# Reworked bookkeeping of the scatter-add ring on the Pool queue, with the final-block values loaded before the expert loops

A Trainium2 kernel in raw Bass, reviewed for correctness before it was run.

## The reference

~~~python
import numpy as np
import jax
import jax.numpy as jnp
def _softmax(x, axis=-1):
    return jax.nn.softmax(x, axis=axis)
def _gelu(x):
    return jax.nn.gelu(x, approximate=True)
def _silu(x):
    return jax.nn.silu(x)
def _sigmoid(x):
    return jax.nn.sigmoid(x)
def _layernorm(x, axis=-1, eps=1e-05):
    m = jnp.mean(x, axis=axis, keepdims=True)
    v = jnp.var(x, axis=axis, keepdims=True)
    return (x - m) / jnp.sqrt(v + eps)
def _scatter_add(tgt, idx, src, axis=0):
    return tgt.at[idx].add(src)
def _segment_sum(src, seg, n):
    return jax.ops.segment_sum(src, seg, n)
kernel_name = 'mk_flamingo_gated_d1_seqx_r4_dd8f09'
def setup_inputs(seed: int=0):
    np.random.seed(seed)
    _w = jnp.asarray
    def _rec_inputs():
        import jax
        import jax.numpy as jnp
        _rk = jax.random.key(seed)
        x = 7.22e-05 + 1 * jax.random.normal(jax.random.fold_in(_rk, 1), (8, 256, 256), jnp.float32)
        _lenS = 256 - jax.random.randint(jax.random.fold_in(_rk, 7), (8,), 0, max(1, 256 // 4) + 1, jnp.int32)
        _lenS2 = 120 - jax.random.randint(jax.random.fold_in(_rk, 8), (8,), 0, max(1, 120 // 4) + 1, jnp.int32)
        _ctx_1024P = jax.random.normal(jax.random.fold_in(_rk, 11), (8, 16, 256), jnp.float32)
        _ctx_1024c = jax.random.dirichlet(jax.random.fold_in(_rk, 511), 0.3 * jnp.ones((16,), jnp.float32), (8, 120))
        _ctx_1024t = jnp.einsum('bsk,bkd->bsd', _ctx_1024c, _ctx_1024P)
        _ctx_1024t = _ctx_1024t * jax.lax.rsqrt(jnp.mean(jnp.square(_ctx_1024t)) + 1e-12) * 0.953939
        ctx_1024 = 4.13588e-05 + 0.999923 * (_ctx_1024t + 0.3 * jax.random.normal(jax.random.fold_in(_rk, 611), (8, 120, 256), jnp.float32))
        _g = jax.random.normal(jax.random.fold_in(_rk, 9001), (2, 1), jnp.float32)
        _g = jnp.sign(_g) * jnp.maximum(jnp.abs(_g), 1.0) + (_g == 0) * 1.0
        g_xattn = _g[0]
        g_ffn = _g[1]
        return (x, ctx_1024, g_xattn, g_ffn)
    x, ctx_1024, g_xattn, g_ffn = _rec_inputs()
    def _L0_xattn_setup():
        import jax, jax.numpy as jnp
        import numpy as np
        Q_HEADS, KV_HEADS, DIMS = (16, 4, 256)
        HEAD_DIM = DIMS // Q_HEADS
        GROUPS = Q_HEADS // KV_HEADS
        ROPE_BASE = 10000.0
        def rope(x):
            s, d = (x.shape[-2], x.shape[-1])
            inv_freq = 1.0 / ROPE_BASE ** (jnp.arange(0, d, 2, dtype=jnp.float32) / d)
            ang = jnp.arange(s, dtype=jnp.float32)[:, None] * inv_freq[None, :]
            cos, sin = (jnp.cos(ang), jnp.sin(ang))
            x1, x2 = (x[..., 0::2], x[..., 1::2])
            out = jnp.stack([x1 * cos - x2 * sin, x1 * sin + x2 * cos], axis=-1)
            return out.reshape(x.shape).astype(x.dtype)
        key = jax.random.key(seed)
        k1, k2, k3, k4, k5, k6 = jax.random.split(key, 6)
        B, S, E = (4, 512, 256)
        q = jax.random.normal(k1, (B, S, E), dtype=jnp.float32)
        kv = jax.random.normal(k2, (B, S, E), dtype=jnp.float32)
        sc = 1.0 / np.sqrt(E)
        Wq = jax.random.normal(k3, (E, Q_HEADS, HEAD_DIM), dtype=jnp.float32) * sc
        Wk = jax.random.normal(k4, (E, KV_HEADS, HEAD_DIM), dtype=jnp.float32) * sc
        Wv = jax.random.normal(k5, (E, KV_HEADS, HEAD_DIM), dtype=jnp.float32) * sc
        Wo = jax.random.normal(k6, (HEAD_DIM, E), dtype=jnp.float32) / np.sqrt(HEAD_DIM)
        return {'q': q, 'kv': kv, 'Wq': Wq, 'Wk': Wk, 'Wv': Wv, 'Wo': Wo}
    _L0_xattn_all = _L0_xattn_setup()
    _L0_xattn_in = {k: v for k, v in _L0_xattn_all.items() if k in ('Wq', 'Wk', 'Wv', 'Wo')}
    del _L0_xattn_all
    def _L0_ffn_setup():
        import jax, jax.numpy as jnp
        import numpy as np
        TOP_K = 2
        key = jax.random.key(seed)
        k1, k2, k3, k4 = jax.random.split(key, 4)
        B, S, H, I, E = (2, 512, 256, 1024, 8)
        return {'hidden_states': jax.random.normal(k1, (B, S, H), jnp.float32), 'gate_w': jax.random.normal(k2, (E, H), jnp.float32) * 0.02, 'gate_up_proj': jax.random.normal(k3, (E, 2 * I, H), jnp.float32) * 0.02, 'down_proj': jax.random.normal(k4, (E, H, I), jnp.float32) * 0.02}
    _L0_ffn_all = _L0_ffn_setup()
    _L0_ffn_in = {k: v for k, v in _L0_ffn_all.items() if k in ('gate_w', 'gate_up_proj', 'down_proj')}
    del _L0_ffn_all
    return {'x': x, 'ctx_1024': ctx_1024, 'g_xattn': g_xattn, 'g_ffn': g_ffn, 'L0_xattn_Wq': _L0_xattn_in['Wq'], 'L0_xattn_Wk': _L0_xattn_in['Wk'], 'L0_xattn_Wv': _L0_xattn_in['Wv'], 'L0_xattn_Wo': _L0_xattn_in['Wo'], 'L0_ffn_gate_w': _L0_ffn_in['gate_w'], 'L0_ffn_gate_up_proj': _L0_ffn_in['gate_up_proj'], 'L0_ffn_down_proj': _L0_ffn_in['down_proj']}
def reference(x, ctx_1024, g_xattn, g_ffn, L0_xattn_Wq, L0_xattn_Wk, L0_xattn_Wv, L0_xattn_Wo, L0_ffn_gate_w, L0_ffn_gate_up_proj, L0_ffn_down_proj):
    import jax
    import jax.numpy as jnp
    def _L0_xattn_ref(q, kv, Wq, Wk, Wv, Wo):
        import jax, jax.numpy as jnp
        import numpy as np
        Q_HEADS, KV_HEADS, DIMS = (16, 4, 256)
        HEAD_DIM = DIMS // Q_HEADS
        GROUPS = Q_HEADS // KV_HEADS
        ROPE_BASE = 10000.0
        def rope(x):
            s, d = (x.shape[-2], x.shape[-1])
            inv_freq = 1.0 / ROPE_BASE ** (jnp.arange(0, d, 2, dtype=jnp.float32) / d)
            ang = jnp.arange(s, dtype=jnp.float32)[:, None] * inv_freq[None, :]
            cos, sin = (jnp.cos(ang), jnp.sin(ang))
            x1, x2 = (x[..., 0::2], x[..., 1::2])
            out = jnp.stack([x1 * cos - x2 * sin, x1 * sin + x2 * cos], axis=-1)
            return out.reshape(x.shape).astype(x.dtype)
        B, S, E = q.shape
        qh = jnp.einsum('bse,ehd->bshd', q, Wq)
        kh = jnp.einsum('bse,ehd->bshd', kv, Wk)
        vh = jnp.einsum('bse,ehd->bshd', kv, Wv)
        qh = qh.reshape(B, S, KV_HEADS, GROUPS, HEAD_DIM).transpose(0, 3, 2, 1, 4)
        kh = kh.transpose(0, 2, 1, 3)
        vh = vh.transpose(0, 2, 1, 3)
        qh = rope(qh)
        kh = rope(kh)
        scores = jnp.einsum('bghsd,bhad->bhsa', qh, kh)
        attn = jax.nn.softmax(scores / HEAD_DIM ** 0.5, axis=-1)
        out = jnp.einsum('bhsa,bhad->bhsd', attn, vh)
        out = out.mean(axis=1)
        return out @ Wo
    def _L0_ffn_ref(hidden_states, gate_w, gate_up_proj, down_proj):
        import jax, jax.numpy as jnp
        import numpy as np
        TOP_K = 2
        B, S, H = hidden_states.shape
        E = gate_w.shape[0]
        x = hidden_states.reshape(-1, H)
        T = x.shape[0]
        probs = jax.nn.softmax(x @ gate_w.T, axis=-1)
        w, idx = jax.lax.top_k(probs, TOP_K)
        w = w / jnp.sum(w, axis=-1, keepdims=True)
        combine = jnp.zeros((T, E), x.dtype).at[jnp.arange(T)[:, None], idx].add(w)
        def step(acc, inputs):
            gup, dn, ce = inputs
            g, u = jnp.split(x @ gup.T, 2, axis=-1)
            acc = acc + ce[:, None] * (jax.nn.silu(g) * u @ dn.T)
            return (acc, None)
        out, _ = jax.lax.scan(step, jnp.zeros_like(x), (gate_up_proj, down_proj, combine.T))
        return out.reshape(B, S, H)
    x = x + jnp.tanh(g_xattn[0]) * _L0_xattn_ref(_layernorm(x, axis=-1), ctx_1024, L0_xattn_Wq, L0_xattn_Wk, L0_xattn_Wv, L0_xattn_Wo)
    x = x + jnp.tanh(g_ffn[0]) * _L0_ffn_ref(_layernorm(x, axis=-1), L0_ffn_gate_w, L0_ffn_gate_up_proj, L0_ffn_down_proj)
    return x
_drawn_inputs = setup_inputs
def setup_inputs(seed=0):
    import zlib
    import numpy as np
    out = dict(_drawn_inputs(seed))
    spreads = {}
    factors = {'L0_ffn_gate_w': 8.211}
    for name, (base, spread) in spreads.items():
        noise = np.random.default_rng([zlib.crc32(name.encode()), seed]).standard_normal(out[name].shape)
        drawn = base * np.exp(spread * noise) if base else spread * noise
        out[name] = jnp.asarray(drawn.astype(out[name].dtype))
    for name, factor in factors.items():
        out[name] = (out[name] * factor).astype(out[name].dtype)
    return out
~~~

## The kernel before

This version passed the check below.

Parts that the change does not touch are left out, as marked.

~~~python
from contextlib import ExitStack
import numpy as np
import concourse.bass as bass
from concourse import mybir
F32 = mybir.dt.float32
F32R = mybir.dt.float32r
BF16 = mybir.dt.bfloat16
I32 = mybir.dt.int32
U32 = mybir.dt.uint32
ALU = mybir.AluOpType
ACT = mybir.ActivationFunctionType
AX = mybir.AxisListType
P = 128
B, S, D = 8, 256, 256
A = 120
KVH, GROUPS, HD = 4, 4, 16
E, I = 8, 1024
T = B * S
NT = T // P
TB = S // P
KC = D // P
HR = 2 * HD
EPS = 1e-5
NBLK = (2 * T + E * (P - 1)) // P
NCOL = NBLK + 5
FULL = 2 * T // P
PAIRS = (FULL - 1) // 2
HALF = I // 2
JH = HALF // P
GU = KC * 2 * I
DN = (I // P) * D
RING = 4
CODES = 8 * (E - 2) + 7
PIECE = GU // 2
CHUNK = 512
assert DN == PIECE
CAP = T + P
SLOTS = E * CAP // P
BEGINS = SLOTS + 2
META = E
XW = D + E + 2
RSTD, SHIFT = E, E + 1
KEEP = 16
SETS = ((0, 1), (2, 3), (4, 5), (6,), (7,))
KEYS = ((0, 1), (1, 4), (4, 8))
SET_OF = {b: g for g, s in enumerate(SETS) for b in s}
ENDS = {s[-1]: g for g, s in enumerate(SETS)}
NS = len(SETS)
PAIR = KVH // 2
RANK_AT = KVH * A
QUAD = P // KVH
assert HD + E <= QUAD and A < P
INV_AT = D + E
PICKS = 2 * TB
DEPTH = 4
BY_POOL = 2
WOG_AT = 160
CONSTS = {}
# ... lines 59 to 67 left out
NCONST = _const_columns()
NKV = 2 * KC * P + KC * KVH * HD + KC * E + 2
NWQ = KC * GROUPS * P
def build_program(nc, x_d, xT_d, ctx_d, kvw_d, wq_d, wo_d, woT_d, gu_d, dn_d, const_d, out_d):
    rows_d = nc.dram_tensor("rows_scratch", (T + P, XW), F32, kind="Internal").ap()
    ctx = ExitStack()
    with ctx:
        def sb(name, shape, dt=F32):
            return ctx.enter_context(nc.sbuf_tensor(name, shape, dt))
        def sem(name):
            return ctx.enter_context(nc.semaphore(name))
# ... lines 79 to 188 left out
        misc = ctx.enter_context(nc.psum_tensor("misc", [P, 512], F32))
        qbank = ctx.enter_context(nc.psum_tensor("qbank", [P, 512], F32))
        sc = ctx.enter_context(nc.psum_tensor("sc", [P, TB, 512], F32))
        pT = ctx.enter_context(nc.psum_tensor("pT", [P, TB, 512], F32))
        att = ctx.enter_context(nc.psum_tensor("att", [P, TB, 512], F32))
# ... lines 194 to 225 left out
        hits_ready, last_hits, upto_ready, inverted, token_at_ready, rows_out, rows_filler, out_init, zero_out = (
            sem(n) for n in ("hits_ready", "last_hits", "upto_ready", "inverted", "token_at_ready", "rows_out", "rows_filler",
                             "out_init", "zero_out"))
        rows_tabled, tab_psum, tables_ready, all_landed = (
            sem(n) for n in ("rows_tabled", "tab_psum", "tables_ready", "all_landed"))
        loads_ended = sem("loads_ended")
        w_in = [sem(f"w_in{p}") for p in range(3)]
        w_hi, w_lo, w_lo_first = sem("w_hi"), sem("w_lo"), sem("w_lo_first")
        x_loaded = [sem(f"x_loaded{p}") for p in range(2)]
        weights_kept, index_kept, index_settled, y_added, y_free = (
            sem(n) for n in ("weights_kept", "index_kept", "index_settled", "y_added", "y_free"))
        den_made, weight_made = sem("den_made"), sem("weight_made")
        x_staged, xT_made, xT_hi, xT_split = (sem(n) for n in ("x_staged", "xT_made", "xT_hi", "xT_split"))
# ... lines 239 to 241 left out
        def gu_part(where, part, col, n):
            flat = gu[:, :, :, :].rearrange("p s q n -> p (s q n)")
            return flat[:, bass.ds(where * (2 * GU) + (part * GU + col), n)]
        def dn_part(where, part, col, n):
            flat = dn[:, :, :, :].rearrange("p s q n -> p (s q n)")
            return flat[:, bass.ds(where * (2 * DN) + (part * DN + col), n)]
        def piece_of(where, part, p):
            return gu_part(where, part, p * PIECE, PIECE) if p < 2 else dn_part(where, part, 0, DN)
# ... lines 250 to 256 left out
        SPAN = 2 * S
        EARLY_CONST = CONSTS["before"][0]
# ... lines 259 to 264 left out
        def _(sp):
# ... lines 266 to 312 left out
            sp.wait_ge(loads_ended, 1)
        @block.gpsimd
        def _(pool):
            nc.gpsimd.memset(ones[:, :], 1.0).then_inc(fills, 1)
            nc.gpsimd.memset(ones_bf[:, :], 1.0).then_inc(fills, 1)
            nc.gpsimd.memset(expo[:, :], -0.5).then_inc(fills, 1)
            nc.gpsimd.memset(v[:, :, :, :], 0.0).then_inc(fills, 1)
            nc.gpsimd.memset(kbd[:, 0:4, :, :], 0.0).then_inc(fills, 1)
            nc.gpsimd.memset(kbd[:, 4:8, :, :], 0.0).then_inc(fills, 1)
            nc.gpsimd.memset(gc_quad[:, :, :], 0.0).then_inc(fills, 1)
            nc.gpsimd.memset(spread[:, :, :, :], 1.0).then_inc(fills, 1)
            pool.sem_inc(y_free, RING)
            pool.wait_ge(fills, 8)
            def split_low(e, p):
                pool.wait_ge(w_hi, 3 * e + (p + 1))
                where = e & 1
                nc.gpsimd.tensor_tensor(piece_of(where, 1, p), wraw[:, p * PIECE:(p + 1) * PIECE],
                                        piece_of(where, 0, p), ALU.subtract).then_inc(w_lo, 1)
            def split_low_first(p):
                pool.wait_ge(w_hi, p + 1)
                for n in range(PIECE // CHUNK):
                    nc.gpsimd.tensor_tensor(chunk_of(1, p, n), wraw[:, p * PIECE + n * CHUNK:p * PIECE + (n + 1) * CHUNK],
                                            chunk_of(0, p, n), ALU.subtract).then_inc(w_lo_first, 1)
            n_step = [0]
            def power(var, b, n, out, sig):
                tmp = vareps[:, n_step[0] % 4, 0:TB * n]
                n_step[0] += 1
                nc.gpsimd.tensor_scalar(tmp, var[:, TB * b:TB * (b + n), 1], EPS, None, ALU.add).then_inc(pool_step, 1)
                pool.wait_ge(pool_step, n_step[0])
                nc.gpsimd.tensor_tensor(out, tmp, expo[:, 0:1].broadcast_to([P, TB * n]), ALU.pow).then_inc(sig, n)
            def score_scale(b, n):
                pool.wait_ge(moments1, TB * (b + n))
                power(mv, b, n, rs[:, TB * b:TB * (b + n)], rs_ready)
            def second_norm(g):
# ... lines 347 to 352 left out
                n_step[0] += 1
                nc.gpsimd.tensor_tensor(tmp, mv2[:, TB * a:TB * (a + n), 0], rstd, ALU.mult).then_inc(pool_step, 1)
                pool.wait_ge(pool_step, n_step[0])
                nc.gpsimd.tensor_scalar(x[:, TB * a:TB * (a + n), D + SHIFT], tmp, -1.0, None, ALU.mult)\
                  .then_inc(rstd2_ready, n)
            def rstd_alone(g):
# ... lines 359 to 362 left out
            def share_out(g):
# ... lines 364 to 369 left out
                n_step[0] += 1
                nc.gpsimd.tensor_tensor(wpart[:, 0:n, :, :], pick[:, a:z, :, :],
                                        odds[:, a:z, :].rearrange("p t (k o) -> p t k o", o=1).broadcast_to([P, n, 2, E]),
                                        ALU.mult).then_inc(pool_step, 1)
                pool.wait_ge(pool_step, n_step[0])
                nc.gpsimd.tensor_tensor(x[:, a:z, D:D + E], wpart[:, 0:n, 0, :], wpart[:, 0:n, 1, :], ALU.add)\
                  .then_inc(row_ready, 1)
            def place_values(g):
                a, z = tiles_of(g)
                pool.wait_ge(slot_ready, g + 1)
                nc.gpsimd.tensor_tensor(
                    value[:, a:z, :], c("token")[:, a:z].rearrange("p (t o) -> p t o", o=1).broadcast_to([P, z - a, 2]),
                    place[:, a:z, :], ALU.subtract).then_inc(value_ready, 1)
                pool.wait_ge(value_ready, g + 1)
            def mark_places(b, n):
                if b >= DEPTH:
                    pool.wait_ge(inverted, b - DEPTH + 1)
                for i in range(n):
                    t, k = TB * b + i // 2, i % 2
                    ins = nc.gpsimd.tensor_scalar(at_place[b % DEPTH][:, i, :], c("place"), place[:, t, k:k + 1],
                                                  value[:, t, k:k + 1], ALU.is_equal, ALU.mult)
                ins.then_inc(hits_ready, 1)
# ... lines 392 to 396 left out
            for t in range(1, B + 1):
# ... lines 398 to 415 left out
                if t == 4:
                    pool.wait_ge(w_lo_first, 3 * (PIECE // CHUNK))
                    pool.sem_inc(w_lo, 3)
            share_out(NS - 1)
            def column(s):
                return pool.value_load(tab[0:1, 4, bass.ds(s, 1)], min_val=0, max_val=SLOTS - 1)
            def keep_index(into, s, i):
                nc.gpsimd.tensor_copy(into[:, i:i + 1], token_at[:, bass.ds(column(s), 1)]).then_inc(index_kept, 1)
            def gather(s, q, index):
                if not isinstance(s, int) or s >= 2:
                    pool.wait_ge(x_staged, s - 1)
                    pool.wait_ge(weights_kept, s - 1)
                pool.sem_inc(index_settled, 1)
                nc.gpsimd.indirect_dma_start(out=xg[:, q, :], out_offset=None, in_=rows_d,
                                             in_offset=bass.IndirectOffsetOnAxis(ap=index, axis=0))                  .then_inc(x_loaded[q], 16)
            def scatter(n, r, index):
                pool.wait_ge(y_out, n + 1)
                pool.sem_inc(index_settled, 1)
                nc.gpsimd.indirect_dma_start(
                    out=out_d, out_offset=bass.IndirectOffsetOnAxis(ap=index, axis=0),
                    in_=y[:, r, :], in_offset=None, compute_op=ALU.add).then_inc(y_added, 16)
            def middle_piece(s):
                v = pool.value_load(tab[0:1, 1, bass.ds(s, 1)], min_val=0, max_val=CODES)
                with pool.If(v > 0):
                    split_low((v >> 3) + 1, 1)
            def end_pieces(s):
                v = pool.value_load(tab[0:1, 2, bass.ds(s, 1)], min_val=0, max_val=CODES)
                with pool.If(v > 0):
                    for p in range(3):
                        with pool.If((v & (1 << p)) > 0):
                            split_low((v >> 3) + 1, p)
            def step(s, r):
                middle_piece(s)
                pool.wait_ge(index_kept, s * 2 + 4)
                here, ahead = (r + 1) % RING, (r + 2) % RING
                scatter(s - 1, r, index_out[:, r:r + 1])
                gather(s + 4, here % 2, index_in[:, here:here + 1])
                keep_index(index_out, s, here)
                keep_index(index_in, s + 5, ahead)
                end_pieces(s)
                pool.wait_ge(y_added, 16 * s)
                pool.sem_inc(y_free, 1)
            pool.wait_ge(token_at_ready, 1)
            pool.wait_ge(rows_filler, 16)
            pool.wait_ge(rows_out, 16 * NS)
            gather(0, 0, token_at[:, 0:1])
            pool.wait_ge(tables_ready, 1)
            keep_index(index_in, 1, 1)
            pool.wait_ge(index_kept, 1)
            gather(1, 1, index_in[:, 1:2])
            for s in range(2, RING):
                keep_index(index_in, s, s)
            nc.gpsimd.tensor_copy(index_out[:, 0:1], token_at[:, 0:1]).then_inc(index_kept, 1)
            pool.wait_ge(index_kept, RING)
            for s in range(2, RING):
                gather(s, s % 2, index_in[:, s:s + 1])
            end_pieces(0)
            keep_index(index_in, RING, 0)
            pool.wait_ge(index_kept, 5)
            gather(RING, 0, index_in[:, 0:1])
            keep_index(index_in, RING + 1, 1)
            pool.wait_ge(zero_out, 16)
            pool.wait_ge(out_init, 16 * B)
            SURE = (FULL - 1) // RING
            with pool.Fori(0, SURE) as i:
                for u in range(RING):
                    step(i * RING + (u + 1), u)
            def steps_while_used(s, r, n):
                used = pool.value_load(tab[0:1, 3, bass.ds(s, 1)], min_val=0, max_val=1)
                with pool.If(used > 0):
                    step(s, r)
                    if n > 1:
                        steps_while_used(s + 1, (r + 1) % RING, n - 1)
            ROUNDS = (NBLK - 1) // RING
            with pool.Fori(SURE, ROUNDS) as i:
                steps_while_used(i * RING + 1, 0, RING)
            steps_while_used(ROUNDS * RING + 1, 0, NBLK - 1 - ROUNDS * RING)
            last = pool.value_load(last_block[0:1, 0:1], min_val=FULL - 1, max_val=NBLK - 1)
            keep_index(index_out, last, RING)
            pool.wait_ge(index_kept, last * 2 + 7)
            scatter(last, 0, index_out[:, RING:RING + 1])
            pool.wait_ge(y_added, 16 * (last + 1))
            pool.sem_inc(all_landed, 1)
        @block.scalar
        def _(act):
            def load_ctx(g):
                a, z = KEYS[g][0] * A, KEYS[g][1] * A
                act.dma_start(ctxT[:, :, a:z], ctx_d[:, :, a:z]).then_inc(ctx_in[g], 16)
            load_ctx(0)
            act.dma_start(const[:, 0:EARLY_CONST], const_d[:, 0:EARLY_CONST]).then_inc(const_in, 16)
            act.dma_start(woT[:, :, :], woT_d).then_inc(woT_in, 16)
            act.dma_start(wo[:, :], wo_d).then_inc(wo_in, 16)
            load_ctx(1)
            load_ctx(2)
            act.wait_ge(wkv_in, 16)
            nc.scalar.activation(tg[:, :], gates, ACT.Tanh).then_inc(tanh_ready, 1)
            def split_high(e, p):
                act.wait_ge(w_in[p], (e + 1) * 16)
                where = e & 1
                nc.scalar.activation(piece_of(where, 0, p), wraw[:, p * PIECE:(p + 1) * PIECE],
                                     ACT.Copy).then_inc(w_hi, 1)
# ... lines 517 to 579 left out
            def stage(s, q):
                act.wait_ge(x_loaded[q], 16 * ((s >> 1) + 1))
                nc.scalar.activation(xs[:, :], xg[:, q, 0:D], ACT.Identity, scale=xg[:, q, D + RSTD:D + RSTD + 1],
                                     bias=xg[:, q, D + SHIFT:D + SHIFT + 1]).then_inc(x_staged, 1)
                nc.scalar.activation(meta[:, bass.ds((s & (KEEP - 1)) * META, META)], xg[:, q, D:D + META], ACT.Copy)\
                  .then_inc(weights_kept, 1)
            def x_high(s, par):
# ... lines 587 to 589 left out
            def gate(s, hf):
                act.wait_ge(gu_made, 2 * s + hf + 1)
                if not isinstance(s, int) or s >= 1:
                    act.wait_ge(h_made, 2 * s + hf - 1)
                nc.scalar.activation(silu[:, hf, :], bank[2 * hf][:, :], ACT.Silu).then_inc(silu_made, 1)
# ... lines 595 to 597 left out
            def middle_piece(s):
                v = act.value_load(tab[0:1, 1, bass.ds(s, 1)], min_val=0, max_val=CODES)
                with act.If(v > 0):
                    split_high((v >> 3) + 1, 1)
            def end_pieces(s):
                v = act.value_load(tab[0:1, 2, bass.ds(s, 1)], min_val=0, max_val=CODES)
                with act.If(v > 0):
                    if not isinstance(s, int) or s >= 1:
                        act.wait_ge(y_made, s)
                    for p in range(3):
                        with act.If((v & (1 << p)) > 0):
                            split_high((v >> 3) + 1, p)
            def step(s, par, first=False):
                gate(s, 0)
                if not first:
                    h_high(s - 1, 1)
                x_high(s + 1, 1 - par)
                stage(s + 2, par)
                if not first:
                    middle_piece(s)
                gate(s, 1)
                h_high(s, 0)
                end_pieces(s)
            stage(0, 0)
            x_high(0, 0)
            stage(1, 1)
            act.wait_ge(tables_ready, 1)
            step(0, 0, first=True)
            with act.Fori(0, PAIRS) as i:
                step(i * 2 + 1, 1)
                step(i * 2 + 2, 0)
            def steps_while_used(i, u):
                s = i * 4 + (FULL - 1 + u)
                used = act.value_load(tab[0:1, 3, bass.ds(s, 1)], min_val=0, max_val=1)
                with act.If(used > 0):
                    step(s, (FULL - 1 + u) % 2)
                    if u < 3:
                        steps_while_used(i, u + 1)
            with act.Fori(0, (NBLK - FULL + 1) // 4) as i:
                steps_while_used(i, 0)
            last = act.value_load(last_block[0:1, 0:1], min_val=FULL - 1, max_val=NBLK - 1)
            h_high(last, 1)
            act.wait_ge(x_loaded[0], 16 * ((last + 6) >> 1))
            act.wait_ge(x_loaded[1], 16 * ((last + 5) >> 1))
            act.sem_inc(loads_ended, 1)
        @block.tensor
        def _(pe):
            wka_v, wkb_v, wv_v, gw_v = (w.rearrange("p (c n) -> p c n", c=KC) for w in (wka, wkb, wv, gw))
            def project_keys(g, to_a, to_b):
                pe.wait_ge(ctx_in[g], 16)
                if g >= 1:
                    pe.wait_ge(krot_ready, g)
                a, z = KEYS[g][0] * A, KEYS[g][1] * A
                for to, w in ((to_a, wka_v), (to_b, wkb_v)):
                    for k in range(KC):
                        mm = nc.tensor.matmul(to[:, 0:z - a], w[:, k, :], ctxT[:, k, a:z],
                                              start=(k == 0), stop=(k == KC - 1))
                mm.then_inc(k_psum, 1)
            def project_values(b0, b1, to):
                for b in range(b0, b1):
                    for k in range(KC):
                        mm = nc.tensor.matmul(to[:, (b - b0) * 64:(b - b0 + 1) * 64], ctxT[:, k, b * A:(b + 1) * A],
# ... lines 660 to 701 left out
            def mix_values(b):
                pe.wait_ge(rden_copied, b + 1)
                quad = lambda ap, n: ap[QUAD * n:QUAD * (n + 1), :]
                for k in range(KC):
                    nc.tensor.matmul(quad(o_ps, k), gc_quad[:, k, :], xT_all[:, k, S * b:S * (b + 1)],
                                     start=True, stop=False)
                pe.wait_ge(pT_copied, TB * (b + 1))
                for hh in range(KVH):
# ... lines 710 to 721 left out
            def ranks(g):
# ... lines 723 to 728 left out
                out = rank_ps[:, 0:wide, :].rearrange("p t e -> p (t e)")
                nc.tensor.matmul(out, ones_bf[:, :], base_bf[:, :, :].broadcast_to([P, wide, E]), start=True, stop=False)
                for t in range(a):
                    nc.tensor.matmul(out, ones_bf[:, :], chosen[:, t:t + 1, :].broadcast_to([P, wide, E]),
                                     start=False, stop=False)
                pe.wait_ge(chosen_ready, g + 1)
                for t in range(a, z):
                    later = a + wide - (t + 1)
                    if later:
                        nc.tensor.matmul(rank_ps[:, t + 1 - a:wide, :].rearrange("p t e -> p (t e)"), ones_bf[:, :],
                                         chosen[:, t:t + 1, :].broadcast_to([P, later, E]), start=False, stop=False)
                nc.tensor.matmul(out, before_bf[:, :], chosen[:, a:a + wide, :].rearrange("p t e -> p (t e)"),
                                 start=False, stop=True).then_inc(rank_psum, 1)
            def invert(b, first, last):
                if b >= B - 2:
                    pe.wait_ge(last_hits, b - (B - 3))
# ... lines 745 to 747 left out
                for i in range(PICKS):
                    mm = nc.tensor.matmul(inv_ps, at_place[b % DEPTH][:, i, :], upto[:, b % DEPTH, i, :],
                                          start=(b == first and i == 0), stop=(b == last and i == PICKS - 1))
                mm.then_inc(inverted, 1)
            pe.wait_ge(fills, 4)
# ... lines 753 to 812 left out
            def transpose_x(s):
                pe.wait_ge(x_staged, s + 1)
                if not isinstance(s, int) or s >= 1:
                    pe.wait_ge(xT_split, s)
                for k in range(KC):
                    mm = nc.tensor.transpose(bank[7][:, k * P:(k + 1) * P], xs[:, k * P:(k + 1) * P], ident)
                mm.then_inc(xT_made, 1)
            def expand(s, par, hf, e):
                if hf == 0:
                    pe.wait_ge(xT_hi, s + 1)
                    pe.wait_ge(w_lo, (e + 1) * 3)
                if not isinstance(s, int) or s >= 1:
                    pe.wait_ge(h_made, 2 * s + hf - 1)
                where = e & 1
# ... lines 827 to 835 left out
            def transpose_h(s, hf):
                pe.wait_ge(h_made, 2 * s + hf + 1)
                if not isinstance(s, int) or s >= 1:
                    pe.wait_ge(hT_split, 2 * s + hf - 1)
                for j in range(JH):
                    mm = nc.tensor.transpose(bank[4 + hf][:, j * P:(j + 1) * P], h[:, hf, j * P:(j + 1) * P], ident)
                mm.then_inc(hT_made, 1)
            def contract(s, hf, e):
                pe.wait_ge(hT_split, 2 * s + hf + 1)
                if hf == 0 and (not isinstance(s, int) or s >= 1):
                    pe.wait_ge(y_out, s)
                where = e & 1
# ... lines 848 to 853 left out
                if hf == 1:
                    mm.then_inc(y_made, 1)
            def expert_of(s):
                return pe.value_load(tab[0:1, 0, bass.ds(s, 1)], min_val=0, max_val=E - 1)
            def step(s, par, first=False):
                e = expert_of(s)
                expand(s, par, 0, e)
                if not first:
                    e_before = expert_of(s - 1)
                    transpose_h(s - 1, 1)
                    contract(s - 1, 0, e_before)
                transpose_x(s + 1)
                expand(s, par, 1, e)
                transpose_h(s, 0)
                if not first:
                    contract(s - 1, 1, e_before)
            pe.wait_ge(pT_copied, TB * B)
            stay_warm(1)
            pe.wait_ge(rows_tabled, 1)
            for k in range(5):
                mm = nc.tensor.matmul(tab_ps[:, k * NCOL:(k + 1) * NCOL], tab_rows[:, k:k + 1], ident[:, 0:NCOL],
                                      start=True, stop=True)
            mm.then_inc(tab_psum, 1)
            stay_warm(1)
            transpose_x(0)
            pe.wait_ge(tables_ready, 1)
            step(0, 0, first=True)
            with pe.Fori(0, PAIRS) as i:
                step(i * 2 + 1, 1)
                step(i * 2 + 2, 0)
            def steps_while_used(i, u):
                s = i * 4 + (FULL - 1 + u)
                used = pe.value_load(tab[0:1, 3, bass.ds(s, 1)], min_val=0, max_val=1)
                with pe.If(used > 0):
                    step(s, (FULL - 1 + u) % 2)
                    if u < 3:
                        steps_while_used(i, u + 1)
            with pe.Fori(0, (NBLK - FULL + 1) // 4) as i:
                steps_while_used(i, 0)
            last = pe.value_load(last_block[0:1, 0:1], min_val=FULL - 1, max_val=NBLK - 1)
            e_last = expert_of(last)
            transpose_h(last, 1)
            contract(last, 0, e_last)
            contract(last, 1, e_last)
        @block.vector
        def _(dve):
            V = nc.vector
            n_step = [0]
            def link(ins):
                n_step[0] += 1
                ins.then_inc(dve_step, 1)
                dve.wait_ge(dve_step, n_step[0])
            def moments(b, of, into, sig):
                for t in range(TB * b, TB * b + TB):
                    V.bn_stats(of[:, t, :], x[:, t, 0:D]).then_inc(dve_step, 1)
                    n_step[0] += 1
                for t in range(TB * b, TB * b + TB):
                    dve.wait_ge(dve_step, n_step[0] - TB + 1 + t - TB * b)
                    V.bn_aggr(into[:, t, :], of[:, t, :]).then_inc(sig, 1)
            def first_moments(b):
                dve.wait_ge(x_in[b], 16)
                moments(b, stats, mv, moments1)
# ... lines 916 to 1002 left out
            def slots(g):
                a, z = tiles_of(g)
                n = z - a
                whole = lambda ap, i: ap[:, i, a:z, :].rearrange("p t k -> p (t k)")
                with nc.allow_low_precision(reason="whole numbers below 2 ** 24"):
                    link(V.tensor_reduce(whole(slot_i, 0), prod[:, 0:n, :, :].rearrange("p t k e -> p (t k) e"),
                                         AX.X, ALU.add))
# ... lines 1010 to 1019 left out
            def value_of_last():
                a, z = tiles_of(NS - 1)
                dve.wait_ge(slot_ready, NS)
                link(V.tensor_tensor(
                    value[:, a:z, :], c("token")[:, a:z].rearrange("p (t o) -> p t o", o=1).broadcast_to([P, z - a, 2]),
                    place[:, a:z, :], ALU.subtract))
            def mark_places(b, first):
                dve.wait_ge(inverted, b - DEPTH + 1)
                for i in range(first, PICKS):
                    t, k = TB * b + i // 2, i % 2
                    ins = V.tensor_scalar(at_place[b % DEPTH][:, i, :], c("place"), place[:, t, k:k + 1],
# ... lines 1031 to 1044 left out
            def find_tokens():
                add_places(NS - 1)
                V.scalar_tensor_tensor(out=token_at[:, :], in0=from_begin[:, 0:SLOTS], scalar=c("filler"),
                                       in1=from_begin[:, 1:SLOTS + 1], op0=ALU.add, op1=ALU.subtract).then_inc(token_at_ready, 1)
            def x_low(s, par):
# ... lines 1050 to 1094 left out
            for t in range(B + 1):
                ranked = ENDS.get(t - 2)
                if t < B:
                    spread_shares(t)
                if ranked is not None:
                    ranks_of_picks(ranked)
                if t + 1 < B:
                    softmax_shift(t + 1)
                if ranked is not None:
                    slots(ranked)
                if t + 2 < B:
# ... lines 1106 to 1127 left out
                if t == B:
                    shift_rows(NS - 2)
                if ranked is not None:
                    for b in SETS[ranked]:
                        mark_slots(b)
# ... lines 1133 to 1162 left out
            aside(V.tensor_tensor(startblk[:, :], endblk[:, :], nblk[:, :], ALU.subtract))
            aside(V.scalar_tensor_tensor(out=code_second[:, :], in0=nblk[:, :], scalar=1.0, in1=c("second"),
                                         op0=ALU.is_gt, op1=ALU.mult))
            link(V.scalar_tensor_tensor(out=code_first[:, :], in0=nblk[:, :], scalar=1.0, in1=c("alone"),
                                        op0=ALU.is_equal, op1=ALU.mult))
            aside(V.tensor_scalar(tab_rows[:, 3:4], endblk[:, E - 1:E], c("row"), None, ALU.is_gt))
            aside(V.scalar_tensor_tensor(out=by_row[:, 3, :], in0=startblk[:, :], scalar=c("row_above"), in1=code_second[:, :],
                                         op0=ALU.is_equal, op1=ALU.mult))
            link(V.tensor_tensor(code_first[:, :], code_first[:, :], c("first"), ALU.add))
            link(V.scalar_tensor_tensor(out=by_row[:, 2, :], in0=startblk[:, :], scalar=c("row"), in1=code_first[:, :],
                                        op0=ALU.is_equal, op1=ALU.mult))
            link(V.tensor_reduce(row_sum[:, :], by_row[:, :, :], AX.X, ALU.add))
            aside(V.tensor_scalar(tab_rows[:, 0:1], row_sum[:, 0:1], float(E - 1), None, ALU.min))
            aside(V.scalar_tensor_tensor(out=tab_rows[:, 4:5], in0=row_sum[:, 1:2], scalar=c("row"), in1=tab_rows[:, 3:4],
                                         op0=ALU.add, op1=ALU.mult))
            aside(V.tensor_copy(tab_rows[:, 1:2], row_sum[:, 3:4]))
            aside(V.tensor_scalar(last_block[:, :], endblk[:, E - 1:E], -1.0, None, ALU.add))
            link(V.tensor_tensor(tab_rows[:, 2:3], row_sum[:, 2:3], row_sum[:, 3:4], ALU.add))
            dve.sem_inc(rows_tabled, 1)
            dve.wait_ge(tab_psum, 1)
            V.tensor_copy(tab[0:1, :, :], tab_ps.rearrange("o (k s) -> o k s", k=5)).then_inc(tables_ready, 1)
            x_low(0, 0)
            def product(s, hf):
                dve.wait_ge(silu_made, 2 * s + hf + 1)
                if not isinstance(s, int) or s >= 1:
                    dve.wait_ge(hT_made, 2 * s + hf - 1)
                V.tensor_tensor(h[:, hf, :], silu[:, hf, :], bank[2 * hf + 1][:, :], ALU.mult).then_inc(h_made, 1)
            def h_low(s, hf):
                dve.wait_ge(hT_hi, 2 * s + hf + 1)
                V.tensor_tensor(hT[:, hf, 1, :], bank[4 + hf][:, :], hT[:, hf, 0, :], ALU.subtract)\
                 .then_inc(hT_split, 1)
            def weigh(s, last=False):
                e = dve.value_load(tab[0:1, 0, bass.ds(s, 1)], min_val=0, max_val=E - 1)
                dve.wait_ge(weights_kept, s + 1)
                kept = meta[:, bass.ds((s & (KEEP - 1)) * META, E)]
                V.tensor_reduce(den[:, :], kept, AX.X, ALU.add).then_inc(den_made, 1)
                dve.wait_ge(den_made, s * 2 + 1)
                V.reciprocal(den[:, :], den[:, :]).then_inc(den_made, 1)
                dve.wait_ge(den_made, s * 2 + 2)
                scale = weight[:, s & 1:(s & 1) + 1] if isinstance(s, int) else weight[:, bass.ds(s & 1, 1)]
                V.tensor_scalar(scale, meta[:, bass.ds((s & (KEEP - 1)) * META + e, 1)], den[:, 0:1], tg[:, 1:2],
                                ALU.mult, ALU.mult).then_inc(weight_made, 1)
                dve.wait_ge(weight_made, s + 1)
                dve.wait_ge(y_made, s + 1)
                if last:
                    dve.wait_ge(y_free, s + RING)
                else:
                    dve.wait_ge(y_free, s + 1)
                out = y[:, 0, :] if last else y[:, :, :].rearrange("p r d -> p (r d)")[:, bass.ds((s & (RING - 1)) * D, D)]
                V.tensor_scalar(out, bank[6][:, 0:D], scale, None, ALU.mult).then_inc(y_out, 1)
            def step(s, par, first=False):
                product(s, 0)
                if not first:
                    h_low(s - 1, 1)
                x_low(s + 1, 1 - par)
                product(s, 1)
                h_low(s, 0)
                if not first:
                    weigh(s - 1)
            step(0, 0, first=True)
            with dve.Fori(0, PAIRS) as i:
                step(i * 2 + 1, 1)
                step(i * 2 + 2, 0)
            def steps_while_used(i, u):
                s = i * 4 + (FULL - 1 + u)
                used = dve.value_load(tab[0:1, 3, bass.ds(s, 1)], min_val=0, max_val=1)
                with dve.If(used > 0):
                    step(s, (FULL - 1 + u) % 2)
                    if u < 3:
                        steps_while_used(i, u + 1)
            with dve.Fori(0, (NBLK - FULL + 1) // 4) as i:
                steps_while_used(i, 0)
            last = dve.value_load(last_block[0:1, 0:1], min_val=FULL - 1, max_val=NBLK - 1)
            h_low(last, 1)
            weigh(last, last=True)
def shape_constants():
    out = np.zeros((P, NCONST), np.float32)
    def put(name, value):
        a, b = CONSTS[name]
        out[:, a:b] = value
    inv = (np.float32(1.0) / np.float32(10000.0) ** (np.arange(0, HD, 2, dtype=np.float32) / np.float32(HD)))
    ang = np.arange(S, dtype=np.float32)[:, None] * inv[None, :].astype(np.float32)
    cos, sin = np.cos(ang).astype(np.float32), np.sin(ang).astype(np.float32)
    row = np.arange(P) % HR
    d = row % HD
    sign = np.where(d % 2 == 0, -1.0, 1.0).astype(np.float32)[:, None]
    put("ident", np.eye(P))
    put("rope", np.where((row < HD)[:, None], cos[:, d // 2].T, sign * sin[:, d // 2].T) / np.float32(HD ** 0.5))
    put("kcos", cos[:A, d // 2].T)
    put("ksin", sign * sin[:A, d // 2].T)
    put("before", np.arange(P)[:, None] < np.arange(P)[None, :])
    put("prio", E - np.arange(E)[None, :])
    put("base", np.arange(E)[None, :] * (CAP // P))
    steps = np.where(np.arange(NT) == 0, -1, P * np.arange(NT))
# ... lines 1257 to 1265 left out
    leads = e <= E - 2
    put("first", np.where(leads, 8 * e + 1, 0)[None, :])
    put("alone", np.where(leads, 6, 0)[None, :])
    put("second", np.where(leads, 8 * e + 4, 0)[None, :])
    return out
def kernel(**inputs):
    import concourse.bacc as bacc
    from concourse.bass_utils import run_bass_kernel_spmd
    x = np.ascontiguousarray(inputs["x"]).reshape(T, D)
# ... lines 1275 to 1308 left out
    arrays = {k: np.ascontiguousarray(a) for k, a in arrays.items()}
    nc = bacc.Bacc("TRN2", target_bir_lowering=False, num_devices=1)
    aps = [nc.dram_tensor(f"in_{k}", a.shape, mybir.dt.from_np(a.dtype), kind="ExternalInput").ap() for k, a in arrays.items()]
    out = nc.dram_tensor("out", (T + P, D), F32, kind="ExternalOutput").ap()
# ... lines 1313 to 1316 left out
~~~

## The change

Each Pool step used to issue the scatter-add of the previous block and then wait for that same scatter to land before ending. The change lets a step wait for the scatter one step older, so that the newest transfer overlaps the next step's work. The output index of each block is also kept in a spare column, so the tail needs no index copy after the loops. The last block's number, and on TensorE its expert, are loaded before the loops on every engine that needs them.

~~~diff
--- before.py
+++ after.py
@@ -443,19 +443,22 @@
                 with pool.If(v > 0):
                     for p in range(3):
                         with pool.If((v & (1 << p)) > 0):
                             split_low((v >> 3) + 1, p)
-            def step(s, r):
+            def step(s, r, first=False):
                 middle_piece(s)
-                pool.wait_ge(index_kept, s * 2 + 4)
+                pool.wait_ge(index_kept, s * 3 + 3)
                 here, ahead = (r + 1) % RING, (r + 2) % RING
                 scatter(s - 1, r, index_out[:, r:r + 1])
                 gather(s + 4, here % 2, index_in[:, here:here + 1])
-                keep_index(index_out, s, here)
+                at = column(s)
+                for i in (here, RING):
+                    nc.gpsimd.tensor_copy(index_out[:, i:i + 1], token_at[:, bass.ds(at, 1)]).then_inc(index_kept, 1)
                 keep_index(index_in, s + 5, ahead)
                 end_pieces(s)
-                pool.wait_ge(y_added, 16 * s)
-                pool.sem_inc(y_free, 1)
+                if not first:
+                    pool.wait_ge(y_added, 16 * (s - 1))
+                    pool.sem_inc(y_free, 1)
             pool.wait_ge(token_at_ready, 1)
             pool.wait_ge(rows_filler, 16)
             pool.wait_ge(rows_out, 16 * NS)
             gather(0, 0, token_at[:, 0:1])
@@ -476,9 +479,12 @@
             keep_index(index_in, RING + 1, 1)
             pool.wait_ge(zero_out, 16)
             pool.wait_ge(out_init, 16 * B)
             SURE = (FULL - 1) // RING
-            with pool.Fori(0, SURE) as i:
+            last = pool.value_load(last_block[0:1, 0:1], min_val=FULL - 1, max_val=NBLK - 1)
+            for u in range(RING):
+                step(u + 1, u, first=(u == 0))
+            with pool.Fori(1, SURE) as i:
                 for u in range(RING):
                     step(i * RING + (u + 1), u)
             def steps_while_used(s, r, n):
                 used = pool.value_load(tab[0:1, 3, bass.ds(s, 1)], min_val=0, max_val=1)
@@ -489,11 +495,11 @@
             ROUNDS = (NBLK - 1) // RING
             with pool.Fori(SURE, ROUNDS) as i:
                 steps_while_used(i * RING + 1, 0, RING)
             steps_while_used(ROUNDS * RING + 1, 0, NBLK - 1 - ROUNDS * RING)
-            last = pool.value_load(last_block[0:1, 0:1], min_val=FULL - 1, max_val=NBLK - 1)
-            keep_index(index_out, last, RING)
-            pool.wait_ge(index_kept, last * 2 + 7)
+            pool.wait_ge(index_kept, last * 3 + 6)
+            pool.wait_ge(y_added, 16 * last)
+            pool.sem_inc(y_free, 1)
             scatter(last, 0, index_out[:, RING:RING + 1])
             pool.wait_ge(y_added, 16 * (last + 1))
             pool.sem_inc(all_landed, 1)
         @block.scalar
@@ -621,8 +627,9 @@
             stage(0, 0)
             x_high(0, 0)
             stage(1, 1)
             act.wait_ge(tables_ready, 1)
+            last = act.value_load(last_block[0:1, 0:1], min_val=FULL - 1, max_val=NBLK - 1)
             step(0, 0, first=True)
             with act.Fori(0, PAIRS) as i:
                 step(i * 2 + 1, 1)
                 step(i * 2 + 2, 0)
@@ -634,9 +641,8 @@
                     if u < 3:
                         steps_while_used(i, u + 1)
             with act.Fori(0, (NBLK - FULL + 1) // 4) as i:
                 steps_while_used(i, 0)
-            last = act.value_load(last_block[0:1, 0:1], min_val=FULL - 1, max_val=NBLK - 1)
             h_high(last, 1)
             act.wait_ge(x_loaded[0], 16 * ((last + 6) >> 1))
             act.wait_ge(x_loaded[1], 16 * ((last + 5) >> 1))
             act.sem_inc(loads_ended, 1)
@@ -876,8 +882,10 @@
             mm.then_inc(tab_psum, 1)
             stay_warm(1)
             transpose_x(0)
             pe.wait_ge(tables_ready, 1)
+            last = pe.value_load(last_block[0:1, 0:1], min_val=FULL - 1, max_val=NBLK - 1)
+            e_last = expert_of(last)
             step(0, 0, first=True)
             with pe.Fori(0, PAIRS) as i:
                 step(i * 2 + 1, 1)
                 step(i * 2 + 2, 0)
@@ -889,10 +897,8 @@
                     if u < 3:
                         steps_while_used(i, u + 1)
             with pe.Fori(0, (NBLK - FULL + 1) // 4) as i:
                 steps_while_used(i, 0)
-            last = pe.value_load(last_block[0:1, 0:1], min_val=FULL - 1, max_val=NBLK - 1)
-            e_last = expert_of(last)
             transpose_h(last, 1)
             contract(last, 0, e_last)
             contract(last, 1, e_last)
         @block.vector
@@ -1180,8 +1186,10 @@
             link(V.tensor_tensor(tab_rows[:, 2:3], row_sum[:, 2:3], row_sum[:, 3:4], ALU.add))
             dve.sem_inc(rows_tabled, 1)
             dve.wait_ge(tab_psum, 1)
             V.tensor_copy(tab[0:1, :, :], tab_ps.rearrange("o (k s) -> o k s", k=5)).then_inc(tables_ready, 1)
+            dve.wait_ge(tables_ready, 1)
+            last = dve.value_load(last_block[0:1, 0:1], min_val=FULL - 1, max_val=NBLK - 1)
             x_low(0, 0)
             def product(s, hf):
                 dve.wait_ge(silu_made, 2 * s + hf + 1)
                 if not isinstance(s, int) or s >= 1:
@@ -1231,9 +1239,8 @@
                     if u < 3:
                         steps_while_used(i, u + 1)
             with dve.Fori(0, (NBLK - FULL + 1) // 4) as i:
                 steps_while_used(i, 0)
-            last = dve.value_load(last_block[0:1, 0:1], min_val=FULL - 1, max_val=NBLK - 1)
             h_low(last, 1)
             weigh(last, last=True)
 def shape_constants():
     out = np.zeros((P, NCONST), np.float32)
~~~

## The check

The check is the build for the chip, then a run in the instruction-level simulator with its race detector on. The run must end, and the outputs must be finite and agree with the reference within bounds. The ways it can end:

A. it passes
B. a data race: two accesses to the same memory (SBUF, PSUM or DRAM) that nothing orders, a PSUM bank conflict among them
C. a semaphore race: a wait that different increments can meet, or an increment or clear that is not ordered with a wait and can change what the wait sees
D. deadlock or hang: instructions wait on each other for ever, whether the build finds the cycle, the simulator stops, or the run times out
E. NaN or inf turns up in an output or on the way
F. wrong values: finite, but they differ from the reference by more than the check allows
G. a read of memory that was never written or still holds another tile's data, or an access out of bounds
H. the build refuses the kernel: no space, an operand or instruction that the hardware rules do not allow, or a check of the builder such as low-precision accumulation
I. the chip stops the program with an error

## The review, before the run

Constants: NBLK = 39, FULL = 32, RING = 4, SURE = 7, ROUNDS = 9, and `last` lies in 31..38.

**`index_kept`.** The prologue makes 6 increments. Each step now makes 3 (two copies into `index_out`, one `keep_index`), so 3s+3 stand before step s. This matches `pool.wait_ge(index_kept, s * 3 + 3)`. After step `last` the count is 3·last+6, which the tail waits for. Safe.

**Trips.** Four unrolled steps cover 1..4, and `Fori(1, SURE)` covers 5..28. The conditional rounds cover 29..36, and the remainder covers 37..38. No step is skipped or doubled.

**`y_free`.** It starts at 4. Step 1 adds nothing, steps 2..last add one each, and the tail adds one, giving last+4. `weigh(last)` waits for `s + RING`, so this is exact. `weigh(s)` waits for s+1, which now comes from Pool step s-2. That step needs `weigh(s-3)` and `stage(s)`, and its weight pieces depend on ScalarE and TensorE work no later than step s-2. DVE reaches `weigh(s)` in step s+1, so there is no cycle.

**Index columns.** Column s%4 is rewritten in step s. Its last reader is `scatter(s-4)`, which step s-2 is meant to have retired. Column RING is read only by the tail. Its rewrites are separated by the `index_kept` wait at the head of each step.

**Early loads of `last`.** Pool, ScalarE and TensorE have already waited for `tables_ready`. DVE gains its own wait. `last_block` is written before the `link` calls that drain `dve_step`. Longer register lifetimes are a small build risk. Multiplying a register by 3 already occurs in `(e + 1) * 3`.

**`y_added`: least trust.** In the old step, `scatter(s - 1, ...)` was followed by a wait for 16·s. That is every increment issued so far, so only one scatter was ever in flight. The new step issues `scatter(s-1)` and then runs `pool.wait_ge(y_added, 16 * (s - 1))`.

Take s = 2. `scatter(0)` was issued in step 1, which waits for nothing under `first=True`. `scatter(1)` is issued in step 2 on the same semaphore. The wait for 16 is meant to prove that `scatter(0)` landed, but up to 32 increments are pending from two transfers that nothing orders. `scatter(1)` can supply all 16, or the two can supply a mixture.

The Trainium skill's page "DMA: Bandwidth & Descriptors" describes this case: two in-flight DMAs sharing a semaphore can satisfy an intermediate wait before the older one lands. It also says that sharing a queue does not order completion. The pattern repeats in every later step. Only the tail's waits for 16·last and 16·(last+1) count every issued increment and are sound.

The rest of the kernel avoids this pattern. `x_loaded` is split by parity, and `gather` waits for `x_staged` before reusing a semaphore. `w_in` is split by piece. `out_init` and `rows_out` are waited for in full.

What hangs on that wait is the `y` ring. `y_free` lets DVE overwrite the slot that `scatter(s-4)` reads, and the reuse of `index_out` columns depends on it too.

**`out_d`.** `scatter(s)` can now be in flight beside `scatter(s-1)`, both with `compute_op=ALU.add`. Adjacent blocks of one expert hold distinct tokens. An expert's last block holds late tokens and the next expert's first block holds early ones, so real rows probably do not overlap. A checker that takes the whole of `out_d` as written would report a DRAM race at the second scatter, before the wait.

**Numerics, shapes, PSUM.** These are untouched. No path produces NaN, and column RING exists because the old tail used it.

A pass requires the detector to treat transfers on one Pool queue as finishing in order. A per-block or alternating pair of semaphores would remove the ambiguity of the wait.

Chances: A 16%, B 24%, C 53%, D 2%, E 0.5%, F 1%, G 0.5%, H 2.5%, I 0.5%.

Forecast: C.

## The result

The version failed with a semaphore race.

~~~text
SemaphoreRace: Pool (I-894) waits for semaphore $187 y_added >= 16, which can be met by Pool (I-567) (incremented it to 16) and also by Pool (I-752) (incremented it to 32): on hardware the wait may pass after either.
~~~

## The repair

A later version passed the same check. Against the failing version:

~~~diff
--- before.py
+++ after.py
@@ -442,28 +442,28 @@
                 v = pool.value_load(tab[0:1, 2, bass.ds(s, 1)], min_val=0, max_val=CODES)
                 with pool.If(v > 0):
                     for p in range(3):
                         with pool.If((v & (1 << p)) > 0):
                             split_low((v >> 3) + 1, p)
             def step(s, r, first=False):
                 middle_piece(s)
                 pool.wait_ge(index_kept, s * 3 + 3)
                 here, ahead = (r + 1) % RING, (r + 2) % RING
+                if not first:
+                    pool.wait_ge(y_added, 16 * (s - 1))
+                    pool.sem_inc(y_free, 1)
                 scatter(s - 1, r, index_out[:, r:r + 1])
                 gather(s + 4, here % 2, index_in[:, here:here + 1])
                 at = column(s)
                 for i in (here, RING):
                     nc.gpsimd.tensor_copy(index_out[:, i:i + 1], token_at[:, bass.ds(at, 1)]).then_inc(index_kept, 1)
                 keep_index(index_in, s + 5, ahead)
                 end_pieces(s)
-                if not first:
-                    pool.wait_ge(y_added, 16 * (s - 1))
-                    pool.sem_inc(y_free, 1)
             pool.wait_ge(token_at_ready, 1)
             pool.wait_ge(rows_filler, 16)
             pool.wait_ge(rows_out, 16 * NS)
             gather(0, 0, token_at[:, 0:1])
             pool.wait_ge(tables_ready, 1)
             keep_index(index_in, 1, 1)
             pool.wait_ge(index_kept, 1)
             gather(1, 1, index_in[:, 1:2])
             for s in range(2, RING):
~~~

## Which parts matter

Each of these was run through the same check:

- only the part of the repair at lines 451 to 451 (from `scatter(s - 1, r, index_out[:, r:r + 1])`) of the failing version: failed with a data race ("RaceCondition: Single-core race (core 0) / WRITE(xT_all) without proper synchronization with prior op READ(xT_all) that updates y_added to 528, but this WRITE only waited on y_added >= 496. The prior op is SDMA packets on SWDGE queue 0 (qPoolDynamic) engines 0,1,2,3,4,5,6,7,8,9,10,11,12,13,14,15 (#69 on engine 0). / Prior Instruction I-2258 :  PL DMACopy out=[dt.float32@out_set:[[256, 2176], [1, 256]]] in=[dt.float32@xT_all_set+916:[[4096, 128], [1, 256]], dt.int32@index_out_set:[[5, 128], [1, 1]], R[Pool_last_index_2256]] queue=qPoolDynamic mode=Copy oo")
- only the part of the repair at lines 458 to 460 (from `if not first:`) of the failing version: deadlocked ("DeadlockException: Deadlock detected! / simulate(): machine quiescent with 6 timeline(s) still parked — deadlock: /   core 0 I-116: parked on SemWait { wait: SyncWait { sync_type: semaphore, id: 180, ant_name: Some("w_lo"), wait_mode: sem_ge_imm, wait_value: Some(7), wait_reg: None }, receive_overhead_ns: 0 }")

## Why

The fault is in the Pool engine's `step`. It calls `scatter(s - 1, r, index_out[:, r:r + 1])`, which issues a transfer that adds 16 to `y_added`. At the end of the same step it runs `pool.wait_ge(y_added, 16 * (s - 1))`. By then s scatters have been issued, numbers 0 to s-1, so up to 16·s increments may arrive. The wait asks for 16 fewer, and the newest scatter may supply some of those it counts.

The message is the first trip on which this occurs:

- Step 1 runs with `first=True`. It issues `scatter(0)` and waits for no `y_added`. This is the first increment, so it is I-567, "incremented it to 16".
- Step 2 issues `scatter(1)`. This is I-752, "incremented it to 32".
- Step 2 ends with a wait for 16·(2-1) = 16. No other step or tail wait on `y_added` asks for 16, so this is I-894.

Nothing between the two scatters waits for the first to land, so the detector sees two increments that can meet one wait. Step 3 repeats the form with 32, and so on. The version before the change waited for 16·s in the same place, which is every increment issued so far.

The repair moves the wait and its `pool.sem_inc(y_free, 1)` in front of `scatter(s - 1, ...)`. There, only scatters 0 to s-2 have been issued, and their total is exactly 16·(s-1). The wait can pass only when all of them have landed. This cures the ordering and does not merely silence the checker. The older scatter may still overlap the rest of its own step and the start of the next, but it no longer overlaps the next scatter.

Both hunks are needed, because the move is an insertion and a deletion.

Insertion alone leaves the old wait and increment at the end of the step. The semaphore race was not reported again, which fits that the second wait asks for a value already reached. `y_free` now rises by two in each step from step 2 on, so `weigh` may refill a `y` slot too early. The reported data race fits this. The reader takes `y_added` to 528 = 16·33, so it is `scatter(32)`. It reads column 0 of `index_out`, and therefore slot 0 of the ring. The write had seen only 496 = 16·31. The text does not name the writing instruction. `weigh(36)` and the last `weigh` both write slot 0.

Deletion alone leaves no `y_free` increment inside the steps. The prologue gives 4, and the next increment is in the tail. DVE reaches `weigh(4)` at the end of its step 5 and waits for `y_free` >= 5. Pool's step 5 calls `scatter(4)`, which waits for `y_out` >= 5, and `weigh(4)` makes that increment. Pool's tail increment comes after all its steps in code order, so each engine waits for the other. The parked wait quoted, `w_lo` >= 7, appears to be a consequence, since Pool also makes `w_lo`. The printed `expand` waits only for multiples of 3, so that waiter is not in the printed lines.

The `index_kept` counts, the spare column `RING`, the unrolled four steps and the early loads of `last` are unchanged in the passing version and have nothing to do with the fault.

The evidence does not settle whether two accumulating scatters into `out_d` would also have been reported as a data race. The repair keeps them apart as well.

## On a chip

The wait could pass early: the Trainium skill's page "DMA: Bandwidth & Descriptors" reports, as observed on trn2 in one test program, that with two DMAs in flight on one semaphore an intermediate wait can pass before the older has landed. An early increment needs some DMA engines still to be working on `scatter(s - 2)`, issued in step s-1, after step s has ended, and no run here shows it happening.

## The review in hindsight

The forecast was right in letter and place. The deciding step was comparing the wait with every increment already issued: "up to 32 increments are pending from two transfers that nothing orders". It worked this out for s = 2, which is the very wait the tool named, and it set it against the old wait of 16·s and the tail's exact waits.

One statement was too strong: "`scatter(1)` can supply all 16". The DMA page says that each engine's increment is a strongly ordered write, landing after all earlier writes from that engine. If `scatter(1)` had posted on all 16 engines, `scatter(0)` would already have landed. The real danger is the mixture, with some engines through both transfers and others through neither.

The proposed cure, "a per-block or alternating pair of semaphores", was not run. The passing version moved the wait and its `y_free` increment ahead of the next scatter, a place where the same count of issued increments comes out exact.

## What to carry to other kernels

When a change relaxes a DMA wait by one transfer to gain overlap, count the increments already issued at the point of the wait. If the total exceeds the awaited value and no earlier wait shows that the older transfers have landed, transfers in flight together can meet the wait in different ways. Here, placing the wait before the next issue made the count exact on one semaphore. When moving such a wait, check that its credit increment still follows it and is made exactly once: in the runs here, a doubled credit gave a data race and a missing one gave a deadlock.
